# A change to a kernel

A Trainium2 kernel in raw Bass. Each change is traced through the code before it is run; then its result is given, and at the end why.

## The inputs

From the reference program:

~~~python
kernel_name = 'mk_xattn_ffn_d1_seqx_r4_57e658'
~~~

The reference program's inputs, by name, type and shape:

~~~text
x: float32 [4, 512, 256]
ctx_1024: float32 [4, 1601, 256]
L0_xattn_Wq: float32 [256, 256]
L0_xattn_bq: float32 [256]
L0_xattn_Wk: float32 [256, 256]
L0_xattn_bk: float32 [256]
L0_xattn_Wv: float32 [256, 256]
L0_xattn_bv: float32 [256]
L0_xattn_Wo: float32 [256, 256]
L0_xattn_bo: float32 [256]
L0_ffn_gate_w: float32 [8, 256]
L0_ffn_w_up: float32 [8, 768, 256]
L0_ffn_w_down: float32 [8, 256, 384]
L0_ffn_sg_gate: float32 [384, 256]
L0_ffn_sg_up: float32 [384, 256]
L0_ffn_sg_down: float32 [256, 384]
~~~

## The kernel

This version passes the check below. Parts that the changes do not touch are left out, as marked.

~~~python
from contextlib import ExitStack
import concourse.bass as bass
from concourse import mybir
P = 128
F32 = mybir.dt.float32
F32R = mybir.dt.float32r
BF16 = mybir.dt.bfloat16
I32 = mybir.dt.int32
ALU = mybir.AluOpType
ACT = mybir.ActivationFunctionType
AX = mybir.AxisListType
NUM_HEADS = 16
# ... lines 13 to 15 left out
DMA = 16
def build(nc, x, ctxT, wqT, bq, wkT, bk, wvT, bv, woT, bo, gwT, wupT, wdnT, sgT, suT, sdT, out):
    B, S, D = x.shape
    H = NUM_HEADS
    DK = D // H
    HG = P // 32
    NG = H // HG
    HH = P // DK
    C = D // P
    QT = S // P
    N = B * S
    T = N // P
    E = gwT.shape[1]
    HALF = sgT.shape[1]
# ... lines 30 to 34 left out
    NJ = TOP_K * T
    NCOL = 2
    NX = 4
    WHO = 2 * TOP_K
    SUM_OF = [t % 2 for t in range(NT)]
    SUMS = [[SUM_OF[:t].count(i) for t in range(NT + 1)] for i in range(2)]
    SCALE = float(DK) ** -0.5
    Q_PART = (0, 0, 1, 1, 0, 2)
    K_PART = (0, 1, 0, 1, 2, 0)
    ROWS = DK * len(Q_PART)
    assert S == 512 and D == 256 and H == 2 * HH and ROWS == 96
    with ExitStack() as ctx:
        def sb(name, shape, dt=F32):
            return ctx.enter_context(nc.sbuf_tensor(name, shape, dt))
        def sem(name):
            return ctx.enter_context(nc.semaphore(name))
        xn_d = nc.dram_tensor("normed_rows", (N + P, D + WHO), F32, kind="Internal").ap()
        acc = [nc.dram_tensor(f"sum_rows{i}", (N + P, D), F32, kind="Internal").ap() for i in range(2)]
        A = ctx.enter_context(nc.psum_tensor("set_a", [P, 4, 512], F32))
        Bk = ctx.enter_context(nc.psum_tensor("set_b", [P, 4, 512], F32))
        pv_bank = Bk[:, 3, :]
        xs_all = sb("x_res", [P, T, D])
        with nc.sbuf_tensor("w_down", [P, M, E * D], F32) as wdn:
            pass
        wdn_lo = sb("w_down_lo", [P, M, E * D], F32R)
        wsg = sb("w_sg", [P, C, HALF])
        wsu = sb("w_su", [P, C, HALF])
        wsd = sb("w_sd", [P, M, D])
# ... lines 63 to 75 left out
        mean = sb("mean", [P, T])
        rstd = sb("rstd", [P, T])
# ... lines 78 to 114 left out
        qstack = part(2 * HH * S // 2).bitcast(BF16).rearrange("p (a h n) -> p a h n", a=2, h=HH)
        kstack = part(2 * HH * S // 2).bitcast(BF16).rearrange("p (a h n) -> p a h n", a=2, h=HH)
        val = part(2 * S).rearrange("p (a n) -> p a n", a=2)
        rem = part(2 * S).rearrange("p (a n) -> p a n", a=2)
        parts = part(2 * 3 * S // 2).bitcast(BF16).rearrange("p (a i n) -> p a i n", a=2, i=3)
# ... lines 120 to 122 left out
        mrows = part(S // 2).bitcast(BF16)
        vaug = part(QT * H * 32).rearrange("p (k h w) -> p k h w", k=QT, h=H)
# ... lines 125 to 133 left out
        bo_bc = part(D)
# ... lines 135 to 137 left out
        zeros = part(D + WHO)
        xs = [attn, attnT.rearrange("p c (k d) -> p (c k) d", d=D)]
# ... lines 140 to 180 left out
        ld_k, ld_q, ld_ctx, ld_v, ld_o, ld_cv, ld_moe, ld_up = (sem(n) for n in
            ("ld_k", "ld_q", "ld_ctx", "ld_v", "ld_o", "ld_cv", "ld_moe", "ld_up"))
        consts, pads, fills, pad_rows = sem("consts"), sem("pads"), sem("fills"), sem("pad_rows")
        xn_stored, acc_zeroed = sem("xn_stored"), sem("acc_zeroed")
        st_done, ln_step, std_ready, xs_ready = sem("st_done"), sem("ln_step"), sem("std_ready"), sem("xs_ready")
        mean_done = sem("mean_done")
        val_ready, part1_ready, rem_ready, part2_ready, parts_ready = (sem(n) for n in
            ("val_ready", "part1_ready", "rem_ready", "part2_ready", "parts_ready"))
        rows_in = [sem(f"rows_in{g}") for g in range(NG)]
        mpart_step, mparts_ready, max_in = (sem(n) for n in
            ("mpart_step", "mparts_ready", "max_in"))
        bo_added = sem("bo_added")
        pv_full, pv_free = sem("pv_full"), sem("pv_free")
        a_full, a_free, b_full, b_free = sem("a_full"), sem("a_free"), sem("b_full"), sem("b_free")
# ... lines 195 to 212 left out
        def heads_in_pair(k):
            return max(2, min(HG, 1024 // ((k + 1) * P)) & ~1)
        def heads_in_bank(k):
            return 1 if k < 2 else min(HG, 512 // (S - k * P))
        R_JOBS = [(k, h, heads_in_pair(k)) for k in range(QT - 1, -1, -1) for h in range(0, HG, heads_in_pair(k))]
        A_GRP = len(R_JOBS)
        A_PRO = 3 + 2 * A_GRP
        A_PER = NG * A_GRP + 2 + 2 + 1 + 1
        A_ALL = A_PRO + B * A_PER - 2 * A_GRP - 3
        S_JOBS = [(k, h, heads_in_bank(k)) for k in range(QT) for h in range(0, HG, heads_in_bank(k))]
        S_N = len(S_JOBS)
        B_SLOT = S_N + 1
        SLOT = [("R", 0), ("PV", 0), ("R", 1), ("PV", 1), ("R", 2),
                ("S", 0), ("R", 3), ("S", 1), ("R", 4), ("S", 2), ("S", 3), ("R", 5), ("S", 4), ("S", 5),
                ("S", 6), ("S", 7), ("PV", 2), ("PV", 3), ("S", 8), ("MAX", 0), ("S", 9), ("S", 10)]
        LOGITS_IN = [A[:, 0, :], A[:, 1, :], pv_bank, A[:, 0, :]]
        assert A_ALL % 2 == 0
        MAX_AT = 9
        assert [n for kind, n in SLOT if kind == "R"] == list(range(A_GRP))
# ... lines 232 to 238 stand in the diff
        B_LAST = B_ATT + B * B_PER - B_SLOT - 1 - NA
        B_LN2 = [B_LAST, B_LAST + C, B_LAST + 2 * C + NA, B_LAST + 3 * C + NA]
        assert B == 4
        assert A_PER % 2 == 0 and B_PER % 3 == 0 and B_SLOT % 3 == 0
        def bank(par):
            return Bk[:, (par - B) % 3, :]
# ... lines 245 to 251 left out
        def down_piece(w, i):
            return w[:, i // 2, i % 2 * E * D // 2:(i % 2 + 1) * E * D // 2]
        block = ctx.enter_context(nc.Block())
        @block.sync
        def _(sp):
            x_t = x.rearrange("b (k p) d -> b p k d", p=P)
            def load_x(b):
                sp.dma_start(xs_all[:, b * QT:(b + 1) * QT, :], x_t[b]).then_inc(ld_x[b], DMA)
            def load_ctx(b, done):
                sp.dma_start(cT[:, :, b * S:(b + 1) * S],
                             ctxT[b].rearrange("(c p) n -> p c n", p=P)[:, :, 0:S]).then_inc(done, DMA)
            load_x(0)
            sp.dma_start(wk, wkT.rearrange("(c p) n -> p c n", p=P)).then_inc(ld_k, DMA)
            load_ctx(0, ld_k)
# ... lines 266 to 297 stand in the diff
                n_b = B_ATT + b * B_PER
                if not final:
                    sp.wait_ge(a_full, A_PRO + b * A_PER - 1)
                    sp.dma_start(cV, ctxT[bass.ds(b + 1, 1)].rearrange("o (c p) n -> p (o c) n", p=P)[:, :, 0:S]
# ... lines 302 to 313 stand in the diff
                        sp.dma_start(rows[0:N].rearrange("(t p) d -> p t d", p=P),
                                     zeros[:, 0:D].rearrange("p (o d) -> p o d", o=1).to_broadcast([P, T, D])
# ... lines 316 to 330 stand in the diff
            def rows_of(dram, b):
                return dram[b * S:(b + 1) * S, 0:D].rearrange("(k p) d -> p k d", p=P)
            for b in range(B - 1):
                sp.wait_ge(xs_ready, B + b + 1)
                sp.dma_start(rows_of(xn_d, b), xn2[:, b * QT:(b + 1) * QT, :]).then_inc(xn_stored, DMA)
            sp.wait_ge(a_free, A_ALL)
            sp.wait_ge(pad_rows, DMA)
            sp.wait_ge(acc_zeroed, 2 * DMA)
            for c in range(C):
                sp.dma_start(wup[:, c, :], wupT[c * P:(c + 1) * P]).then_inc(ld_up, DMA)
            sp.wait_ge(who_ready, TOP_K)
            sp.dma_start(xn_d[0:N, D:D + WHO].rearrange("(t p) i -> p t i", p=P), who).then_inc(who_stored, DMA)
            sp.wait_ge(e_up, NT)
            for i in (1, 0):
                sp.wait_ge(added[i], DMA * SUMS[i][NT])
                for b in range(B):
                    sp.dma_start(y_sum[i][:, b * QT:(b + 1) * QT, :], rows_of(acc[i], b)).then_inc(y_in[i][b], DMA)
            sp.wait_ge(stored, DMA * 2 * B)
        @block.gpsimd
        def _(pool):
# ... lines 351 to 359 left out
            pool.wait_ge(pads, 5)
            g.affine_select(out=identb[:], in_=identb[:], compare_op=ALU.not_equal, fill=1.0, base=0,
                            pattern=[[-1, P]], channel_multiplier=1).then_inc(consts, 1)
            g.affine_select(out=maskb[:], in_=maskb[:], compare_op=ALU.is_ge, fill=MASKED, base=0,
                            pattern=[[-1, P]], channel_multiplier=1).then_inc(consts, 1)
# ... lines 365 to 381 stand in the diff
            def remainders(u):
                for a in range(2):
                    pool_turn(part1_ready, 2 * u + a + 1)
                    g.tensor_tensor(rem[:, a, :], val[:, a, :], parts[:, a, 0, :], ALU.subtract).then_inc(rem_ready, 1)
            def part3(u):
                for a in range(2):
                    pool_turn(part2_ready, 2 * u + a + 1)
                    g.tensor_tensor(parts[:, a, 2, :], rem[:, a, :], parts[:, a, 1, :],
                                    ALU.subtract).then_inc(parts_ready, 1)
            def mask_group(n, last=False, split=None):
                if split is not None:
                    remainders(split)
                for k in range(QT):
                    if k == 2 and split is not None:
                        part3(split)
                    jobs = sum(job[0] <= k for job in S_JOBS)
                    pool_turn(b_free, n + jobs + (1 if jobs > MAX_AT and not last else 0))
# ... lines 399 to 410 stand in the diff
            g.iota(io8, [[0, T], [1, E]], base=E, channel_multiplier=0,
                   allow_small_or_imprecise_dtypes=True).then_inc(rconsts, 1)
            g.iota(k128, [[0, E], [P, T]], base=0, channel_multiplier=0,
                   allow_small_or_imprecise_dtypes=True).then_inc(rconsts, 1)
            g.iota(tio, [[1, NT], [0, E]], base=0, channel_multiplier=0,
# ... lines 416 to 420 left out
            def count(dst, pattern, base, per_partition):
                g.iota(dst, pattern, base=base, channel_multiplier=per_partition,
                       allow_small_or_imprecise_dtypes=True).then_inc(rconsts, 1)
            count(io_slot, [[1, P]], 0, 0)
            count(io_tile, [[1, NT]], 0, 0)
            count(row_of, [[0, TOP_K], [P, T]], -N, 0)
            count(io_p, [[0, 1]], 0, 1)
            count(io_np, [[0, 1]], N, 1)
# ... lines 429 to 433 left out
            def rows_in_tile(t):
                g.indirect_dma_start(e_x[:, t % NX, :], None, xn_d,
                                     bass.IndirectOffsetOnAxis(token_of[:, t:t + 1], 0)).then_inc(e_in[t % NX], DMA)
            def add_rows(t):
# ... lines 438 to 441 left out
                g.indirect_dma_start(acc[i], bass.IndirectOffsetOnAxis(token_of[:, t:t + 1], 0),
                                     e_y[:, t % 2, :], None, compute_op=ALU.add).then_inc(added[i], DMA)
# ... lines 444 to 454 left out
        def _(pe):
            mm, tr = nc.tensor.matmul, nc.tensor.transpose
            def ln_transposes(b):
                pe.wait_ge(xs_ready, b + 1)
                for c in range(C):
                    for j in range(QT):
                        last = tr(Bk[:, 2 * LN_PAIR[b] + c, j * P:(j + 1) * P],
                                  xs[b % 2][:, j, c * P:(c + 1) * P], ident[:])
                last.then_inc(b_full, 1)
            def rowmax_scores(g, j, n, par):
                pe.wait_ge(a_free, n - 1)
                k, h0, heads = R_JOBS[j]
                w = (k + 1) * P
                in_bank = heads // 2 if k else HG
                for i in range(heads):
                    h = g % 2 * HG + h0 + i
                    dst = pair(A, par)[:, i // in_bank, i % in_bank * w:(i % in_bank + 1) * w]
# ... lines 472 to 474 left out
                last.then_inc(a_full, 1)
            def maxima(n, par, g_count, first=False):
                pe.wait_ge(mparts_ready, g_count)
                if not first:
                    pe.wait_ge(b_free, n - 2)
                for k in range(QT):
                    last = mm(bank(par)[0:3 * HG, k * P:(k + 1) * P],
                              mparts[:, k].rearrange("p i h -> p (i h)"), identb[:], start=True, stop=True)
                last.then_inc(b_full, 1)
            def scoresT(g, j, n, par):
                pe.wait_ge(b_free, n - 2)
                k, h0, heads = S_JOBS[j]
# ... lines 487 to 491 left out
                last.then_inc(b_full, 1)
            def probs_v(g, count, k):
                if k == 0:
                    pe.wait_ge(pv_free, count)
                pe.wait_ge(p_masked, count * QT + k + 1)
                for h in range(HG):
                    last = mm(pv_bank[32 * h:32 * h + 32, k * P:S], vaug[:, k, HG * g + h, :],
# ... lines 499 to 501 left out
            def project_v(n, par, b, src=cV, tiles=range(QT)):
                if tiles[0] == 0:
                    pe.wait_ge(a_free, n - 1)
                    if src is cV:
                        pe.wait_ge(ld_cv, DMA * b)
                for k in tiles:
                    for c in range(C):
                        last = mm(pair(A, par)[:, k // 2, (k % 2) * D:(k % 2 + 1) * D],
                                  src[:, c, k * P:(k + 1) * P], wv[:, c, :], start=c == 0, stop=c == C - 1)
                if tiles[-1] == QT - 1:
                    last.then_inc(a_full, 1)
            def project(par, a, half, b):
                w, src = ((wq, xnT), (wk, cT))[a]
                for c in range(C):
# ... lines 516 to 543 stand in the diff
                     pv=True):
                at = 0
                if projection:
                    projection(*rows)
                    at = 1
                if wait_rows:
                    pe.wait_ge(*wait_rows)
                for kind, j in SLOT:
                    if kind == "R" and rows:
                        rowmax_scores((g + 1) % NG, j, rows[0] + at + j, rows[1] + at + j)
                    elif kind == "PV" and pv:
                        probs_v((g - 1) % NG, count - 1, j)
                    elif kind == "S":
                        if j == 0:
                            pe.wait_ge(max_in, DMA * (count + 1))
                        skip = 1 if rows and j >= MAX_AT else 0
                        scoresT(g, j, n_b + j + skip, par_b + j + skip)
                    elif kind == "MAX" and rows:
                        maxima(n_b + MAX_AT, par_b + MAX_AT, count + 2)
            pe.wait_ge(b_free, B_GRP0)
            slot(0, 0, B_GRP0, B_GRP0, (3 + A_GRP, 3 + A_GRP), wait_rows=(rows_in[1], DMA * 12), pv=False)
            pe.wait_ge(a_free, A_PRO)
            def ln2_transposes(b):
                pe.wait_ge(xs_ready, B + b + 1)
                for c in range(C):
                    n = B_LN2[b] + c
                    pe.wait_ge(b_free, n - 2)
                    for j in range(QT):
                        last = tr(bank(n)[:, j * P:(j + 1) * P], xn2[:, b * QT + j, c * P:(c + 1) * P], ident[:])
                    last.then_inc(b_full, 1)
            def logits(b):
# ... lines 575 to 578 left out
                pe.wait_ge(b_free, B_LN2[b] + C)
# ... lines 580 to 589 left out
            def batch(b, final):
                n_a, par_a = A_PRO + b * A_PER, A_PRO
                n_b, par_b = B_ATT + b * B_PER, B_ATT
                count = b * NG
                def next_half(half):
                    def projection(n, par):
                        pe.wait_ge(a_free, n - 1)
                        project(par, 0, half, b + 1)
                        project(par, 1, half, b + 1).then_inc(a_full, 1)
                    return None if final else projection
                for g in range(1, NG):
                    wait_rows = ((rows_in[g + 1], DMA * 12 * (b + 1)) if g + 1 < NG else
                                 (rows_in[0], DMA * 12 * (b + 2)) if not final else None)
                    projection = next_half(g // 2) if g != 2 else None
                    rows = None if final and g == 3 else (n_a, par_a)
                    slot(g, count + g, n_b, par_b, rows, projection, wait_rows)
                    if rows is not None:
                        jobs = A_GRP + (projection is not None)
                        n_a, par_a = n_a + jobs, par_a + jobs
                        n_b, par_b = n_b + 1, par_b + 1
                    n_b, par_b = n_b + S_N, par_b + S_N
                if final:
# ... lines 612 to 614 left out
                    n_b, par_b = n_b + C, par_b + C
                else:
                    slot(0, count + NG, n_b, par_b, (n_a, par_a), wait_rows=(rows_in[1], DMA * 12 * (b + 2)))
                    n_a, par_a = n_a + A_GRP, par_a + A_GRP
                    n_b, par_b = n_b + B_SLOT, par_b + B_SLOT
                pe.wait_ge(pv_free, count + NG)
                for i in range(2):
# ... lines 622 to 626 left out
                    last.then_inc(a_full, 1)
# ... lines 628 to 630 left out
                else:
                    ln2_transposes(1)
                    n_b, par_b = n_b + C, par_b + C
                pe.wait_ge(a_free, n_a)
                for tiles in A_TILES:
                    pe.wait_ge(b_free, n_b - 2)
# ... lines 637 to 639 left out
                    last.then_inc(b_full, 1)
                    n_b, par_b = n_b + 1, par_b + 1
# ... lines 642 to 647 left out
                pe.wait_ge(b_free, n_b)
# ... lines 649 to 652 left out
                last.then_inc(a_full, 1)
# ... lines 654 to 717 left out
            def up(t, a, e):
                pe.wait_ge(e_xTr, t + 1)
                for i in range(2):
                    for c in range(C):
                        cols = bass.ds(e * (2 * HALF) + i * HALF, HALF)
                        dst = A[:, 2 * a + i, 0:HALF]
# ... lines 724 to 734 left out
            def down(t, a, e):
# ... lines 736 to 738 left out
                dst = Bk[:, 2, 0:D]
# ... lines 740 to 750 left out
            first = [expert(t) for t in range(3)]
# ... lines 752 to 786 left out
        def _(act):
            copy = lambda o, i: nc.scalar.activation(o, i, ACT.Copy)
# ... lines 789 to 792 left out
            def part1(u, n, moved=None):
                if moved is not None:
                    groups, count = moved
                    for g in groups:
                        act.wait_ge(rows_in[g], DMA * 12 * count)
                for a in range(2):
                    act.wait_ge(*((val_ready, u + 1), (a_free, n + 1))[a])
                    copy(parts[:, a, 0, :], val[:, a, :]).then_inc(part1_ready, 1)
            def part2(u):
                for a in range(2):
                    act.wait_ge(rem_ready, 2 * u + a + 1)
                    copy(parts[:, a, 1, :], rem[:, a, :]).then_inc(part2_ready, 1)
# ... lines 805 to 829 stand in the diff
                                         ACT.Exp).then_inc(b_free, 1)
                    n, par = n + 1, par + 1
                    if split is not None and (k, h + heads) == (1, HG):
                        part2(split)
                    if j in down:
                        down_hi(down[j])
                return n, par
            def ln2_copies(b):
                for c in range(C):
                    n = B_LN2[b] + c
                    act.wait_ge(b_full, n + 1)
                    copy(xn2T[:, c, b * S:(b + 1) * S], bank(n)).then_inc(b_free, 1)
            def p_v(g, count):
                act.wait_ge(pv_full, count + 1)
                copy(oT[:, g, :], pv_bank).then_inc(pv_free, 1)
            def batch(b, final):
                n, par = B_ATT + b * B_PER, B_ATT
                n_a = A_PRO + b * A_PER
                count = b * NG
                for g in range(1, NG):
                    u = None
# ... lines 851 to 857 stand in the diff
                    p_v(NG - 1, count + NG - 1)
                    ln2_copies(0)
# ... lines 860 to 876 stand in the diff
            def logits_copy(b):
                act.wait_ge(lt_full, b + 1)
                copy(lgT[b], LOGITS_IN[b][0:E, :]).then_inc(lt_read, 1)
            ln2_copies(2)
            logits_copy(0)
            logits_copy(1)
            deviations(3, T - QT, T)
            logits_copy(2)
            act.wait_ge(xs_ready, 2 * B)
            nc.scalar.dma_start(xn_d[(B - 1) * S:N, 0:D].rearrange("(k p) d -> p k d", p=P),
                                xn2[:, (B - 1) * QT:T, :]).then_inc(xn_stored, DMA)
# ... lines 888 to 895 left out
            def hi_parts(pieces):
                for i in pieces:
                    copy(piece(wup_hi, i), piece(wup, i)).then_inc(up_hi, 1)
# ... lines 899 to 920 left out
            def hidden_t(t, a):
                act.wait_ge(e_ht, t + 1)
                copy(e_hT_hi[:, a], Bk[:, 1, 0:M * P].rearrange("p (c n) -> p c n", c=M)).then_inc(e_hThi, 1)
# ... lines 924 to 947 left out
            for c in range(2 * B):
# ... lines 949 to 953 left out
                nc.scalar.dma_start(o_t[:, two, :], xs_all[:, two, :]).then_inc(stored, DMA)
        @block.vector
        def _(dve):
            v = nc.vector
            def moments(i, lo, hi, seen):
                me, mo, qe, qo = (stats[:, lo:hi, k] for k in (1, 4, 2, 5))
                mean_, a, c = mean[:, lo:hi], st_a[:, lo:hi], st_c[:, lo:hi]
                dve.wait_ge(st_done, seen)
                v.tensor_tensor(mean_, me, mo, ALU.add).then_inc(ln_step, 1)
                v.tensor_tensor(c, qe, qo, ALU.add).then_inc(ln_step, 1)
                v.tensor_tensor(a, me, mo, ALU.subtract).then_inc(ln_step, 1)
                dve.wait_ge(ln_step, 5 * i + 3)
                v.scalar_tensor_tensor(out=a, in0=a, scalar=0.25, in1=a, op0=ALU.mult,
                                       op1=ALU.mult).then_inc(ln_step, 1)
                v.tensor_scalar(mean_, mean_, 0.5, None, ALU.mult).then_inc(mean_done, 1)
                v.tensor_scalar(c, c, 1.0 / D, EPS, ALU.mult, ALU.add).then_inc(mean_done, 1)
                dve.wait_ge(ln_step, 5 * i + 4)
                dve.wait_ge(mean_done, 3 * i + 2)
                v.tensor_tensor(a, a, c, ALU.add).then_inc(ln_step, 1)
                dve.wait_ge(std_ready, i + 1)
                v.reciprocal(rstd[:, lo:hi], std[:, lo:hi]).then_inc(mean_done, 1)
                dve.wait_ge(mean_done, 3 * i + 3)
            def normalised(b, dst):
                for j in range(QT):
                    t = b * QT + j
                    last = v.tensor_scalar(dst(j), xs_all[:, bass.ds(t, 1), :], mean[:, bass.ds(t, 1)],
                                           rstd[:, bass.ds(t, 1)], ALU.subtract, ALU.mult)
                return last
            def statistics(b):
                dve.wait_ge(ld_x[b], DMA)
                for j in range(QT):
                    v.bn_stats(stats[:, b * QT + j, :], xs_all[:, b * QT + j, :]).then_inc(st_done, 1)
            def values(n, half, par):
                dve.wait_ge(a_full, n + 1)
                for a, (bias, scale) in enumerate(((bqc, SCALE), (bkc, 1.0))):
                    last = v.tensor_scalar(val[:, a, :], pair(A, par)[:, a, :], bias[:, half:half + 1], scale,
                                           ALU.add, ALU.mult)
                    last.then_inc(a_free if a else val_ready, 1)
            def remainders(u):
                for a in range(2):
                    dve.wait_ge(part1_ready, 2 * u + a + 1)
                    v.tensor_tensor(rem[:, a, :], val[:, a, :], parts[:, a, 0, :], ALU.subtract).then_inc(rem_ready, 1)
            def part3(u):
                for a in range(2):
                    dve.wait_ge(part2_ready, 2 * u + a + 1)
                    last = v.tensor_tensor(parts[:, a, 2, :], rem[:, a, :], parts[:, a, 1, :], ALU.subtract)
                    last.then_inc(parts_ready, 1)
            statistics(0)
# ... lines 1002 to 1011 stand in the diff
                bb = bv_bc.rearrange("p (o h i) -> p o h i", o=1, h=H).to_broadcast([P, QT, H, DK])
                v.tensor_tensor(vaug[:, :, :, 0:DK], vv, bb, ALU.add).then_inc(a_free, 1)
# ... lines 1014 to 1023 stand in the diff
                if k:
                    src = pair(A, par)[:, :, 0:heads // 2 * (k + 1) * P].rearrange("p a (h n) -> p a h n",
                                                                                 h=heads // 2)
                    dst = mneg[:, k, h:h + heads].rearrange("p (a h) -> p a h", a=2)
                else:
                    src = pair(A, par)[:, 0, :].rearrange("p (h n) -> p h n", h=HG)
                    dst = mneg[:, k, :]
                v.tensor_reduce(dst, src, AX.X, ALU.max, negate=True).then_inc(a_free, 1)
            def max_parts(n, g_count):
# ... lines 1033 to 1036 left out
                v.tensor_tensor(mrem, mneg, mparts[:, :, 0, :], ALU.subtract).then_inc(mpart_step, 1)
                dve.wait_ge(mpart_step, s0 + 2)
                v.tensor_copy(mparts[:, :, 1, :], mrem).then_inc(mpart_step, 1)
                dve.wait_ge(mpart_step, s0 + 3)
                v.tensor_tensor(mparts[:, :, 2, :], mrem, mparts[:, :, 1, :], ALU.subtract).then_inc(mparts_ready, 1)
            for g in range(2):
# ... lines 1043 to 1057 stand in the diff
                                ALU.subtract).then_inc(dn_lo, 1)
            def batch(b, final):
                n, par = A_PRO + b * A_PER, A_PRO
                for g in range(1, NG + 1):
                    splits = g in (1, 3) and not final
                    if final and g >= NG - 1:
# ... lines 1064 to 1070 left out
                    max_parts(n, b * NG + g + 2)
                if final:
                    for i in range(2 * M):
                        down_lo(i)
                    moments(2, 0, T - QT, 2 * T - QT)
                    normalised(0, ln2_row(0)).then_inc(xs_ready, 1)
                    normalised(1, ln2_row(1)).then_inc(xs_ready, 1)
                for i in range(2):
                    dve.wait_ge(a_full, n + 1)
                    o = pair(A, par).rearrange("p k (h w) -> p k h w", w=32)
                    rci = rc[:, 2 * i:2 * i + 2, :]
                    v.reciprocal(rci, o[:, :, :, DK]).then_inc(rc_ready, 1)
                    dve.wait_ge(rc_ready, 2 * b + i + 1)
                    v.tensor_tensor(attn[:, 2 * i:2 * i + 2, :].rearrange("p k (h i) -> p k h i", h=H),
                                    o[:, :, :, 0:DK],
                                    rci.rearrange("p k (h o) -> p k h o", o=1).to_broadcast([P, 2, H, DK]),
                                    ALU.mult).then_inc(a_free, 1)
                    n, par = n + 1, par + 1
                if not final:
                    add_v(n, par)
                    n, par = n + 1, par + 1
# ... lines 1092 to 1097 stand in the diff
                dve.wait_ge(a_free, n + 1)
                for j in range(QT):
                    v.bn_stats(stats[:, bass.ds(b * QT + j, 1), :],
# ... lines 1101 to 1107 stand in the diff
            moments(3, T - QT, T, 2 * T)
            normalised(3, ln2_row(3)).then_inc(xs_ready, 1)
            steps = [0]
            def link(ins):
                steps[0] += 1
                ins.then_inc(route, 1)
                dve.wait_ge(route, steps[0])
            def over_e(col):
                return col.rearrange("p (t o) -> p t o", o=1).to_broadcast([P, T, E])
# ... lines 1117 to 1120 left out
            def shared_h(b, m):
                dve.wait_ge(s_sg, b * M + m + 1)
                up_ = (A[:, 1, :], A[:, 3, :])[(b * M + m) % 2]
                v.tensor_tensor(sg[:, m, :], up_, sg[:, m, :], ALU.mult).then_inc(s_h, 1)
            def shared_y(b):
                dve.wait_ge(s_y, b + 1)
                rows = xs_all[:, bass.ds(b * QT, QT), :]
                v.tensor_tensor(rows, Bk[:, 2:4, :].rearrange("p a (k d) -> p (a k) d", k=2), rows,
                                ALU.add).then_inc(s_yfree, 1)
# ... lines 1130 to 1140 left out
            v.tensor_tensor(dl, m2, m1, ALU.subtract).then_inc(d_ready, 1)
            v.tensor_tensor(selb, oh1, oh2, ALU.add).then_inc(sel_ready, 1)
# ... lines 1143 to 1148 left out
            v.tensor_tensor(who[:, :, 1:2], ex.rearrange("p (t o) -> p t o", o=1), who[:, :, 0:1],
                            ALU.mult).then_inc(who_ready, 1)
# ... lines 1151 to 1192 left out
            def lo_part(i):
                dve.wait_ge(up_hi, i + 1)
                v.tensor_tensor(piece(wup_lo, i), piece(wup, i), piece(wup_hi, i), ALU.subtract).then_inc(up_lo, 1)
# ... lines 1196 to 1199 left out
            hot_slots(range(T + T // 2, NJ)).then_inc(hot_built, 1)
# ... lines 1201 to 1206 left out
            v.tensor_reduce(tok, lists, AX.X, ALU.add).then_inc(hot_read, 1)
            dve.wait_ge(hot_read, 1)
            v.tensor_scalar(token_of[:], tok, io_np, None, ALU.add).then_inc(lists_ready, 1)
# ... lines 1210 to 1215 left out
            def rows_lo(t, a):
                dve.wait_ge(e_xhi, t + 1)
                v.tensor_tensor(e_xT_lo[:, a], Bk[:, 0, 0:C * P].rearrange("p (c n) -> p c n", c=C),
                                e_xT_hi[:, a], ALU.subtract).then_inc(e_xTr, 1)
            def weights(t, x, first=False):
# ... lines 1221 to 1223 left out
                v.scalar_tensor_tensor(out=both, in0=e_x[:, x, D + TOP_K:D + WHO], scalar=expert_f[:, bass.ds(t, 1)],
                                       in1=e_x[:, x, D:D + TOP_K], op0=ALU.is_equal, op1=ALU.mult).then_inc(e_w2, 1)
                dve.wait_ge(e_w2, t + 1)
                v.tensor_reduce(weight_of[:, bass.ds(t, 1)], both, AX.X, ALU.add).then_inc(e_wr, 1)
            def hidden(t, a):
                dve.wait_ge(e_sgr, t + 1)
                v.tensor_tensor(e_h[:, a, :], A[:, 2 * a + 1, 0:HALF], e_sg[:, a, :], ALU.mult).then_inc(e_hr, 1)
            def hidden_lo(t, a):
                dve.wait_ge(e_hThi, t + 1)
                v.tensor_tensor(e_hT_lo[:, a], Bk[:, 1, 0:M * P].rearrange("p (c n) -> p c n", c=M),
                                e_hT_hi[:, a], ALU.subtract).then_inc(e_hTr, 1)
            def result(t, a, free=None):
# ... lines 1236 to 1238 left out
                v.tensor_scalar(e_y[:, a, :], Bk[:, 2, 0:D], weight_of[:, bass.ds(t, 1)], None,
                                ALU.mult).then_inc(e_yr, 1)
# ... lines 1241 to 1282 left out
            def add_sum(i, at, ready):
                dve.wait_ge(*ready)
                v.tensor_tensor(xs_all[:, at, :], xs_all[:, at, :], y_sum[i][:, at, :], ALU.add).then_inc(y_added, 1)
# ... lines 1286 to 1293 left out
            for i in range(2):
                dve.wait_ge(y_added, B + 2 * (B - 1) + i + 1)
                rows = xs_all[:, (B - 1) * QT + 2 * i:(B - 1) * QT + 2 * i + 2, :]
                v.tensor_tensor(rows, Bk[:, 2 + i, :].rearrange("p (k d) -> p k d", k=2), rows,
                                ALU.add).then_inc(s_yfree, 1)
# ... lines 1299 to 1329 left out
~~~

## The check

Each version is built for the chip and then run in the instruction-level simulator with its race detector on. The run must end, and the outputs must be finite and agree with the reference within bounds. A version can fail by a data race, a semaphore race, a deadlock, NaN or inf, wrong values, a read of memory that it has not written, or a refusal by the build. The simulator fills memory that was never written with NaN and refuses most reads of bytes that still belong to an earlier tile.

## Change 1, to the kernel above

~~~diff
--- before.py
+++ after.py
@@ -232,7 +232,7 @@
         assert [n for kind, n in SLOT if kind == "S"] == list(range(S_N))
         A_TILES = [range(i, min(i + 3, C * QT)) for i in range(0, C * QT, 3)]
         NA = len(A_TILES)
-        LN_JOB, LN_PAIR, MAX_0 = (0, 2, 3, 4), (0, 0, 1, 0), 1
+        LN_JOB, LN_PAIR, MAX_0 = (0, 1, 2, 3), (0, 0, 1, 0), 4
         B_GRP0 = B + 1
         B_ATT = B_GRP0 + B_SLOT
         B_PER = NG * B_SLOT + NA
@@ -266,32 +266,33 @@
             sp.dma_start(wq, wqT.rearrange("(c p) n -> p c n", p=P)).then_inc(ld_q, DMA)
             sp.dma_start(bqc, bq).then_inc(ld_q, DMA)
             sp.dma_start(bkc, bk).then_inc(ld_q, DMA)
-            load_x(1)
+            for b in range(1, B):
+                load_x(b)
             sp.dma_start(wv, wvT.rearrange("(c p) n -> p c n", p=P)).then_inc(ld_v, DMA)
             sp.dma_start(bv_bc, bv.partition_broadcast(P)).then_inc(ld_v, DMA)
-            for b in range(2, B):
-                load_x(b)
             for b in range(1, B):
                 load_ctx(b, ld_ctx)
             sp.dma_start(wo, woT.rearrange("(c p) n -> p c n", p=P)).then_inc(ld_o, DMA)
             sp.dma_start(bo_bc, bo.partition_broadcast(P)).then_inc(ld_o, DMA)
-            def stack(g, u):
+            def stack_part(g, u, a, part):
                 half, mine = g // 2, slice(g % 2 * 64, g % 2 * 64 + 64)
                 heads = slice(g % 2 * HG, g % 2 * HG + HG)
-                for part, made in enumerate((part1_ready, part2_ready, parts_ready)):
-                    for a, (dst, order) in enumerate(((qstack, Q_PART), (kstack, K_PART))):
-                        sp.wait_ge(made, 2 * u + a + 1)
-                        for j, part_of in enumerate(order):
-                            if part_of == part:
-                                sp.dma_start(dst[DK * j:DK * (j + 1), half, heads, :],
-                                             parts[mine, a, part, :]).then_inc(rows_in[g], DMA)
-            def max_rows(g, n):
-                sp.wait_ge(b_free, n + 1)
-                h = g % 2 * HG
-                sp.dma_start(qstack[ROWS:ROWS + 3, g // 2, h:h + HG, :], mrows[0:3 * HG, :]).then_inc(max_in, DMA)
-            stack(0, 0)
-            stack(1, 0)
-            max_rows(0, MAX_0)
+                dst, order = ((qstack, Q_PART), (kstack, K_PART))[a]
+                sp.wait_ge((part1_ready, part2_ready, parts_ready)[part], 2 * u + a + 1)
+                for j, part_of in enumerate(order):
+                    if part_of == part:
+                        sp.dma_start(dst[DK * j:DK * (j + 1), half, heads, :],
+                                     parts[mine, a, part, :]).then_inc(rows_in[g], DMA)
+            def stack(g, u):
+                for part in range(3):
+                    for a in range(2):
+                        stack_part(g, u, a, part)
+            stack_part(0, 0, 0, 0)
+            stack_part(0, 0, 1, 0)
+            for part in (1, 2):
+                stack_part(0, 0, 0, part)
+            for part in range(3):
+                stack_part(1, 0, 0, part)
             stack(2, 1)
             stack(3, 1)
             def batch(b, final):
@@ -302,12 +303,11 @@
                                  ).then_inc(ld_cv, DMA)
                 if not final:
                     stack(0, 2 * b + 2)
-                max_rows(2, n_b + MAX_AT)
                 if not final:
                     sp.wait_ge(b_full, n_b + B_SLOT)
                     stack(1, 2 * b + 2)
-                max_rows(3, n_b + B_SLOT + MAX_AT)
                 if final:
+                    sp.wait_ge(max_in, DMA * NG * B)
                     for w, w_dram in ((wsg, sgT), (wsu, suT), (wsd, sdT), (gw, gwT)):
                         sp.dma_start(w[:], w_dram.rearrange("(c p) n -> p c n", p=P)).then_inc(ld_moe, DMA)
                     for rows in acc:
@@ -316,15 +316,12 @@
                                      ).then_inc(acc_zeroed, DMA)
                 else:
                     stack(2, 2 * b + 3)
-                    max_rows(0, n_b + 2 * B_SLOT + MAX_AT)
                     sp.wait_ge(b_full, n_b + 3 * B_SLOT)
                     stack(3, 2 * b + 3)
-                    max_rows(1, n_b + 3 * B_SLOT + MAX_AT)
                     sp.dma_start(wdn[:, bass.ds(b, 1), :], wdnT[bass.ds(b * P, P)].rearrange("p (o n) -> p o n", o=1)
                                  ).then_inc(ld_dn, DMA)
             sp.wait_ge(fills, 3)
             sp.dma_start(xn_d[N:N + P, :], zeros).then_inc(pad_rows, DMA)
-            max_rows(1, B_GRP0 + MAX_AT)
             with sp.Fori(0, B - 1) as b:
                 batch(b, False)
             batch(B - 1, True)
@@ -365,17 +362,25 @@
             g.affine_select(out=beforeb[:], in_=beforeb[:], compare_op=ALU.is_ge, fill=1.0, base=0,
                             pattern=[[-1, P]], channel_multiplier=1).then_inc(consts, 1)
             pool.wait_ge(consts, 4)
+            pool.wait_ge(xs_ready, 1)
+            g.memset(vaug, 1.0).then_inc(fills, 1)
+            g.memset(zeros, 0.0).then_inc(fills, 1)
             g.memset(kstack[ROWS:P], 1.0).then_inc(fills, 1)
-            pool.wait_ge(fills, 1)
-            g.memset(zeros, 0.0).then_inc(fills, 1)
-            g.memset(vaug, 1.0).then_inc(fills, 1)
             g.memset(credit[:, 0:1], 0.0).then_inc(s_yfree, 1)
             g.memset(credit[:, 1:2], 0.0).then_inc(e_yr, 1)
-            pool.wait_ge(ld_o, DMA * 2)
-            pool.wait_ge(xs_ready, B)
-            g.tensor_tensor(xs_all[:], xs_all[:],
-                            bo_bc.rearrange("p (o d) -> p o d", o=1).to_broadcast([P, T, D]),
-                            ALU.add).then_inc(bo_added, 1)
+            pool.wait_ge(mean_done, 6)
+            for b in range(1, B):
+                if b > 1:
+                    pool.wait_ge(b_full, LN_JOB[b - 2] + 1)
+                for j in range(QT):
+                    t = b * QT + j
+                    last = g.tensor_scalar(xs[b % 2][:, j:j + 1, :], xs_all[:, t:t + 1, :], mean[:, t:t + 1],
+                                           rstd[:, t:t + 1], ALU.subtract, ALU.mult)
+                last.then_inc(xs_ready, 1)
+            def add_bo(b):
+                rows = xs_all[:, bass.ds(b * QT, QT), :]
+                g.tensor_tensor(rows, rows, bo_bc.rearrange("p (o d) -> p o d", o=1).to_broadcast([P, QT, D]),
+                                ALU.add).then_inc(bo_added, 1)
             def pool_turn(signal, count):
                 pool.wait_ge(signal, count)
                 pool.sem_inc(pool_turns)
@@ -399,12 +404,20 @@
                     diag = pT[k][:, :, 0:P]
                     g.affine_select(out=diag, in_=diag, compare_op=ALU.is_ge, fill=0.0, base=0,
                                     pattern=[[0, HG], [1, P]], channel_multiplier=-1).then_inc(p_masked, 1)
+            remainders(1)
+            part3(1)
             mask_group(B_GRP0)
+            pool.wait_ge(ld_o, DMA * 2)
+            pool.wait_ge(xs_ready, B)
             with pool.Fori(0, B - 1) as b:
                 for s in range(NG):
                     mask_group(B_ATT + b * B_PER + s * B_SLOT, split={0: 2 * b + 2, 2: 2 * b + 3}.get(s))
+                    if s == 1:
+                        add_bo(b)
             for s in range(NG - 1):
                 mask_group(B_ATT + (B - 1) * B_PER + s * B_SLOT, last=s == NG - 2)
+                if s == 1:
+                    add_bo(B - 1)
             pool.wait_ge(a_free, A_ALL)
             g.iota(io, [[0, T], [1, E]], base=0, channel_multiplier=0,
                    allow_small_or_imprecise_dtypes=True).then_inc(rconsts, 1)
@@ -516,28 +529,30 @@
                     last = mm(pair(A, par)[:, a, :], w[:, c, half * P:(half + 1) * P],
                               src[:, c, bass.ds(b * S, S)], start=c == 0, stop=c == C - 1)
                 return last
-            pe.wait_ge(ld_k, 2 * DMA)
-            for half in range(2):
-                project(half, 1, half, 0)
             pe.wait_ge(consts, 1)
             ln_transposes(0)
+            pe.wait_ge(ld_k, 2 * DMA)
+            project(0, 1, 0, 0)
             pe.wait_ge(b_free, 1)
             pe.wait_ge(ld_q, 3 * DMA)
-            for half in range(2):
-                project(half, 0, half, 0).then_inc(a_full, 1)
+            project(0, 0, 0, 0).then_inc(a_full, 1)
+            project(1, 1, 1, 0)
+            project(1, 0, 1, 0).then_inc(a_full, 1)
             pe.wait_ge(ld_v, DMA * 2)
             project_v(2, 2, 0, cT)
             pe.wait_ge(consts, 4)
-            pe.wait_ge(fills, 3)
             pe.wait_ge(rows_in[0], DMA * 12)
             for j in range(A_GRP):
                 rowmax_scores(0, j, 3 + j, 3 + j)
-            maxima(MAX_0, B + 2, 1, first=True)
-            ln_transposes(1)
-            pe.wait_ge(b_free, MAX_0 + 1)
-            ln_transposes(2)
+                if j == 1:
+                    ln_transposes(1)
+                if j == 3:
+                    ln_transposes(2)
             pe.wait_ge(b_free, LN_JOB[1] + 1)
             ln_transposes(3)
+            pe.wait_ge(b_free, LN_JOB[2] + 1)
+            maxima(MAX_0, B + 2, 1, first=True)
+            pe.wait_ge(fills, 3)
             pe.wait_ge(ld_ctx, DMA * (B - 1))
             pe.wait_ge(ld_o, DMA * 2)
             def slot(g, count, n_b, par_b, rows=None, projection=None, wait_rows=None,
@@ -805,25 +820,43 @@
             def ln_copy(b):
                 act.wait_ge(b_full, LN_JOB[b] + 1)
                 copy(xnT[:, :, b * S:(b + 1) * S], pair(Bk, LN_PAIR[b])).then_inc(b_free, 1)
+            def stack_keys(g, kinds):
+                mine, heads = slice(g * 64, g * 64 + 64), slice(g * HG, g * HG + HG)
+                for part in kinds:
+                    act.wait_ge((part1_ready, part2_ready, parts_ready)[part], 2)
+                    for j, part_of in enumerate(K_PART):
+                        if part_of == part:
+                            nc.scalar.dma_start(kstack[DK * j:DK * (j + 1), 0, heads, :],
+                                                parts[mine, 1, part, :]).then_inc(rows_in[g], DMA)
+            def max_rows(n, par, g):
+                act.wait_ge(b_full, n + 1)
+                copy(mrows[0:3 * HG, :], bank(par)[0:3 * HG, :]).then_inc(b_free, 1)
+                act.wait_ge(b_free, n + 1)
+                h = g % 2 * HG
+                nc.scalar.dma_start(qstack[ROWS:ROWS + 3, g // 2, h:h + HG, :], mrows[0:3 * HG, :]
+                                    ).then_inc(max_in, DMA)
             ln_copy(0)
             part1(0, 0)
             part2(0)
+            stack_keys(0, (1, 2))
             deviations(1, QT, T)
+            stack_keys(1, (0, 1, 2))
+            ln_copy(1)
             part1(1, 1, ((0, 1), 1))
+            ln_copy(2)
             part2(1)
-            def max_rows(n, par):
-                act.wait_ge(b_full, n + 1)
-                copy(mrows[0:3 * HG, :], bank(par)[0:3 * HG, :]).then_inc(b_free, 1)
+            ln_copy(3)
+            max_rows(MAX_0, B + 2, 0)
             def down_hi(i):
                 if i == 0:
                     act.wait_ge(ld_dn, DMA * M)
                 copy(down_piece(wdn_hi, i), down_piece(wdn, i)).then_inc(dn_hi, 1)
-            def exps(n, par, pv=None, rows=True, split=None, down={}):
+            def exps(n, par, pv=None, rows=None, split=None, down={}):
                 for j, (k, h, heads) in enumerate(S_JOBS):
                     if pv and j == MAX_AT:
                         p_v(*pv)
-                    if rows and j == MAX_AT:
-                        max_rows(n, par)
+                    if rows is not None and j == MAX_AT:
+                        max_rows(n, par, rows)
                         n, par = n + 1, par + 1
                     act.wait_ge(b_full, n + 1)
                     nc.scalar.activation(pT[k][:, h:h + heads, :], bank(par)[:, 0:heads * (S - k * P)],
@@ -851,7 +884,8 @@
                     if g != 2 and not final:
                         u, job = (2 * b + 2, n_a) if g == 1 else (2 * b + 3, n_a + 2 * A_GRP + 1)
                         part1(u, job, ((2, 3), b + 1) if g == 1 else ((0, 1), b + 2))
-                    n, par = exps(n, par, (g - 1, count + g - 1), not (final and g == NG - 1), u,
+                    n, par = exps(n, par, (g - 1, count + g - 1),
+                                  None if final and g == NG - 1 else (g + 1) % NG, u,
                                   {3: 2 * g - 2, 7: 2 * g - 1} if final else {})
                 if final:
                     deviations(2, 0, T - QT)
@@ -860,17 +894,14 @@
                     ln2_copies(1)
                     n, par = n + 2 * C, par + 2 * C
                 else:
-                    n, par = exps(n, par, (NG - 1, count + NG - 1))
+                    n, par = exps(n, par, (NG - 1, count + NG - 1), 1)
                 for tiles in A_TILES:
                     act.wait_ge(b_full, n + 1)
                     w = len(tiles) * P
                     copy(attnT.rearrange("p c n -> p (c n)")[:, tiles[0] * P:tiles[0] * P + w],
                          bank(par)[:, 0:w]).then_inc(b_free, 1)
                     n, par = n + 1, par + 1
-            max_rows(MAX_0, B + 2)
-            for b in range(1, B):
-                ln_copy(b)
-            exps(B_GRP0, B_GRP0)
+            exps(B_GRP0, B_GRP0, None, 1)
             with act.Fori(0, B - 1) as b:
                 batch(b, False)
             batch(B - 1, True)
@@ -1002,10 +1033,13 @@
             moments(0, 0, QT, QT)
             normalised(0, lambda j: xs[0][:, j:j + 1, :]).then_inc(xs_ready, 1)
             statistics(1)
+            statistics(2)
             values(0, 0, 0)
             remainders(0)
             part3(0)
             values(1, 1, 1)
+            statistics(3)
+            moments(1, QT, T, T)
             def add_v(n, par):
                 dve.wait_ge(a_full, n + 1)
                 vv = pair(A, par).rearrange("p a (k h i) -> p (a k) h i", k=2, h=H)
@@ -1014,10 +1048,6 @@
             dve.wait_ge(fills, 3)
             dve.wait_ge(ld_v, DMA * 2)
             add_v(2, 2)
-            for b in range(2, B):
-                statistics(b)
-            moments(1, QT, T, T)
-            normalised(1, lambda j: xs[1][:, j:j + 1, :]).then_inc(xs_ready, 1)
             def rowmax(j, n, par):
                 k, h, heads = R_JOBS[j]
                 dve.wait_ge(a_full, n + 1)
@@ -1043,15 +1073,7 @@
                 for j in range(A_GRP):
                     n = 3 + g * A_GRP + j
                     rowmax(j, n, n)
-                    if g == 0 and j == 1:
-                        remainders(1)
-                    if g == 0 and j == 3:
-                        part3(1)
                 max_parts(3 + (g + 1) * A_GRP, g + 1)
-                if g == 0:
-                    for b in range(2, B):
-                        dve.wait_ge(b_full, LN_JOB[b - 2] + 1)
-                        normalised(b, lambda j: xs[b % 2][:, j:j + 1, :]).then_inc(xs_ready, 1)
             def down_lo(i):
                 dve.wait_ge(dn_hi, i + 1)
                 v.tensor_tensor(down_piece(wdn_lo, i), down_piece(wdn, i), down_piece(wdn_hi, i),
@@ -1092,6 +1114,7 @@
                 if final:
                     normalised(2, ln2_row(2)).then_inc(xs_ready, 1)
                 dve.wait_ge(a_full, n + 1)
+                dve.wait_ge(bo_added, b + 1)
                 rows = xs_all[:, bass.ds(b * QT, QT), :]
                 v.tensor_tensor(rows, pair(A, par).rearrange("p a (k d) -> p (a k) d", k=2), rows,
                                 ALU.add).then_inc(a_free, 1)
@@ -1101,7 +1124,6 @@
                                xs_all[:, bass.ds(b * QT + j, 1), :]).then_inc(st_done, 1)
             def ln2_row(b):
                 return lambda j: xn2[:, b * QT + j:b * QT + j + 1, 0:D]
-            dve.wait_ge(bo_added, 1)
             with dve.Fori(0, B - 1) as b:
                 batch(b, False)
             batch(B - 1, True)
~~~

### Trace

1. Hunks in order.
- `LN_JOB` becomes (0,1,2,3) and `MAX_0` becomes 4; these set the `b_full`/`b_free` numbering.
- SP: x loads come earlier. The prologue `stack` is split into `stack_part`. `max_rows` DMAs leave SP. A `max_in` wait is added in the final batch.
- Pool: waits on `xs_ready` 1, reorders the memsets, drops `pool.wait_ge(fills, 1)`. It takes over normalising batches 1 to 3 into `xs`, plus `remainders(1)` and `part3(1)`. The `bo` add becomes per batch.
- PE: prologue reordered. `fills` 3 moves after `maxima`.
- ACT: gains `stack_keys` DMAs into `kstack` and the `mrows` DMA into `qstack[96:99]`. `ln_copy(1..3)` come earlier.
- DVE: `statistics` and `moments(1)` come earlier. `bo_added` is waited per batch.

2. B jobs in the prologue. PE order: `ln_transposes(0..3)`, then `maxima`, so `b_full` reaches 1,2,3,4,5. ACT order: `ln_copy(0..3)` waits for `b_full` 1..4, and `max_rows(4,…)` waits for 5. The total is 5 = `B_GRP0`.
Banks:
- ln0 uses 0,1 and ln1 uses 0,1. PE passed `b_free` 1 before ln1.
- ln2 uses 2,3, for the first time.
- ln3 uses 0,1 after `b_free` `LN_JOB[1]+1` = 2.
- `maxima` uses `bank(6)` = bank 2, after `b_free` 3, which is `ln_copy(2)`.
Each reuse has its wait.

3. `xs` on Pool. b=1 writes `xs[1]`. b=2 writes `xs[0]` after `b_full` 1, and b=3 writes `xs[1]` after `b_full` 2. `mean_done` 6 is the reciprocal of `moments(1)`, with increments 4, 5, 6 in order. DVE gives `xs_ready` 1 and Pool waits for it before giving 2, 3, 4, so the count has one order. The operands are SBUF, fp32, with [P,1] pointers. The lines of `pair` and `deviations` are left out.

4. Is there a cycle in the prologue?
- DVE: `values(0)`, `remainders(0)`, `part3(0)` (`parts_ready` 2), `values(1)`, `statistics(3)`, then `moments(1)`, which needs `std_ready` 2.
- ACT: `stack_keys(0,(1,2))` needs `parts_ready` 2, then `deviations(1)` runs. DVE supplies `ln_step` before its own `std_ready` wait.
- PE: `rowmax_scores` j=0 needs `a_free` 2 from `values(1)`. j=1 needs 3 from `add_v`, which follows `moments(1)` and `fills` 3. Pool gives `fills` 3 before its `mean_done` wait.
- ln1 needs `xs_ready` 2. `ln_copy(1)` follows, then `part1(1)`, which needs `rows_in[0]` and `rows_in[1]`, both fed only by u=0 parts.
- Pool b=3 needs `b_full` 2, then `remainders(1)` needs `part1(1)`.
- ACT `ln_copy(2)` needs ln2, issued after j=3, which needs `a_free` 5 from DVE `rowmax` alone.
- `part2(1)` needs `rem_ready` 3 and 4 from Pool.
The chain runs forward throughout.

5. DMA counts. Each of `Q_PART` and `K_PART` has 6 DMAs.
- `rows_in[0]`: SP q part 0 gives 3, k part 0 gives 3, q parts 1,2 give 3, ACT k parts 1,2 give 3. That is 12.
- `rows_in[1]`: SP q gives 6, ACT k gives 6. That is 12.
The waits are for the full 192. Later increments to `rows_in[0]` need `part1_ready` 5, behind ACT's `rows_in` waits and behind the slot in which PE passed its own. ACT's `stack_keys` waits for 2 = 2u+a+1 with a=1, which matches the index read.

6. `values(1)` overwrites `val` after DVE's `remainders(0)`, and `rem_ready` depends on `part1_ready`, so ACT's reads are done. Pool's `remainders(1)` writes `rem` after `part1_ready` 3, which is later on ACT than `part2(0)`. `part1(1)` itself waits on `rows_in`, whose DMAs followed `part3(0)`. `rem_ready` 1,2 and `parts_ready` 1,2 come from DVE, and 3,4 from Pool behind that same chain. `pool_turn` is called three more times in pairs, four calls in all on a recount (2 in `remainders`, 2 in `part3`); any consumer of `pool_turns` is in lines left out.

7. `mrows` and `max_in` on ACT. The copy increments `b_free` to n+1, and ACT waits for n+1 before the DMA reads `mrows`. Does the next copy overwrite `mrows` before the DMA ends? The next copy waits on `b_full` for `maxima` at slot job 9. That is after `pe.wait_ge(max_in, DMA*(count+1))` at S0 of the same slot, so the DMA is complete. The same chain keeps one DMA in flight on `max_in`.
Count: 2 in the prologue, 4 in each of 3 batches, 2 in the final batch (g=1,2), giving 16 = `NG*B`. SP's new wait of 256 is reachable.
Groups: prologue 0,1, then 2,3,0,1, as SP had them.
The write into `qstack[96:99, g//2]` follows a `b_full` from a later slot than the last read of that group.

8. Waits lost by SP. These are the `b_free` waits inside `max_rows`.
- `stack(0,2b+2)` had none before it.
- `stack(1,2b+2)` waits on `b_full` n_b+12, by which PE is past slot 0's reads of group 1? Group 1's scores run in slot g=1, jobs n_b to n_b+11, so `b_full` n_b+12 covers them.
- `stack(2,2b+3)` overwrites group 2, read in slot g=2. It waits on `part1_ready` for u=2b+3, issued on ACT at g=3 after all exps of g=2, so those matmuls are done.
- `stack(3,…)` waits on `b_full` n_b+36, the end of slot g=3.
- The `wdn` load lost the wait for n_b+46 and now follows `stack(3)`. `wdn` is allocated and freed at once, so it shares its bytes with `wdn_lo`, allocated next; some users of `wdn_lo` are in lines left out.
- `pad_rows` keeps `fills` 3.
- The final batch's loads wait on `max_in` 256, which is later than the old `b_free` wait.

9. Pool memsets. `vaug`, `zeros` and `kstack[96:128]` are issued with no wait between them. The old code had one wait after the first. They are separate parts and every consumer waits for 3. `kstack[96:]` is first read after `pe.wait_ge(fills, 3)` if the row-max matmuls read only rows 0:96; those operands are left out. The DMAs write rows 0:96, which are disjoint from the memset.

10. `add_bo(b)` writes `xs_all` batch b on Pool. Earlier readers:
- Pool's normalise, covered by `xs_ready` 4.
- DVE `bn_stats`, covered by `mean_done` 6.
- `normalised(0)`, covered by `xs_ready` 1.
`bo_bc` is covered by `ld_o`. DVE waits for `bo_added` b+1 before its add. `add_bo` runs at s=1 of the batch, ahead of that point, and in the final batch s=1 exists in `range(3)`. Is `bo_bc` still live then? It precedes `a_free` `A_ALL`.

11. No printed line gives a race, a count mismatch or a cycle. The riskiest new accesses are Pool's writes to `xs`, closed by `pool.wait_ge(b_full, LN_JOB[b - 2] + 1)`, and the reuse of `mrows`, closed by PE's `max_in` wait. The open points are `wdn` overlap and the row-max operands, with a data race the likeliest form if either bites. The version is expected to pass.

Verdict before the run: it passes the check (chance of passing: 66 in 100).

### Result

The version failed with a data race.

~~~text
RaceCondition: Serialization hazard (Pool instruction with Q7 core 6 writing SBUF partitions 96-111 then Pool instruction with Q7 core 0 writing SBUF partitions 96-111): the earlier instruction is Pool instruction #16 and engine Pool is only synchronized with Pool instructions through #14 when the current instruction issues; two Q7 cores both reading, or both writing, the same 16 SBUF partitions at the same time can corrupt data and hang the Pool engine (seen on trn2 hardware). Make the Pool engine wait for the earlier instruction's completion before it issues the current one.
Earlier instruction:
I-314 :  PL Memset out=[dt.float32@attention_set+35196:[[35840, 128], [1, 260]]] mode=Const constant=0  update:S[fills]++1
Current instruction:
I-315 :  PL Memset out=[dt.bfloat16@attention_set+6916096:[[71680, 32], [1, 8192]]] mode=Const constant=16256  update:S[fills]++1
~~~

## Trying a fix

The message names Pool #16, `g.memset(zeros, 0.0)` over 128 partitions, where core 6 serves 96-111, and then `g.memset(kstack[ROWS:P], 1.0)` over 32 partitions. With `ROWS` = 96, cores counted from the start partition put core 0 on 96-111. Pool is synchronized only through #14, so neither `vaug` nor `zeros` is known complete. Change 1 moved the `kstack` fill last and removed `pool.wait_ge(fills, 1)`; step 9 judged disjoint bytes sufficient, but the hazard concerns cores. A repair needs `fills` 2 before the `kstack` fill. The same slip follows it: the `credit` fills, likely spanning all partitions, return 96-111 to core 6, so `fills` 3 is needed there. Waits at both core changes keep the new order, with `vaug` first.

~~~diff
--- before.py
+++ after.py
@@ -366,5 +366,7 @@
             g.memset(vaug, 1.0).then_inc(fills, 1)
             g.memset(zeros, 0.0).then_inc(fills, 1)
+            pool.wait_ge(fills, 2)
             g.memset(kstack[ROWS:P], 1.0).then_inc(fills, 1)
+            pool.wait_ge(fills, 3)
             g.memset(credit[:, 0:1], 0.0).then_inc(s_yfree, 1)
             g.memset(credit[:, 1:2], 0.0).then_inc(e_yr, 1)
~~~

The only increments that can precede the first wait are those of `vaug` and `zeros`, so count 2 means both fills ended. Count 3 adds the `kstack` fill before any later Pool work changes the cores again. Both waits are fed by earlier Pool instructions and cannot close a cycle, and no total changes. The remaining risk is a second fault hidden by this early stop, in the moved normalisation, the ACT DMAs or the left-out users of `pool_turns`. Chance of passing: 84 in 100.

The patched version passed the check.

The run confirms the reported pair: with both waits the patched version passed the simulator, though it was not run on a chip. The patch cures the fault and keeps `vaug` first. It gives up the overlap of the `kstack` fill with its Pool neighbours. The try's "A repair needs `fills` 2 before the `kstack` fill" holds only for the new order: the passing kernel issued the `kstack` fill first and waited for `fills` 1 after it. The `fills` 3 wait was not run alone, and its cause rests on a guess at the partitions of `credit`, whose allocation is left out. The code shows no other place that has to be mended.

## Why change 1 failed

The deciding rule comes from the message: two Q7 cores must not both read, or both write, the same 16 partitions at once, even where the bytes are disjoint. In the passing kernel the `kstack` memset stood between `pool.wait_ge(consts, 4)` and `pool.wait_ge(fills, 1)`, so its Pool neighbours were ordered on both sides.

The Trainium skill's "GPSIMD Engine Reference" agrees that consecutive Pool instructions do not hold the cores together, and warns of stale reads. The message says that two cores on the same 16 partitions can corrupt data and hang the Pool engine, as seen on trn2 hardware.

The trace in hindsight. Step 9 reached the lines and closed them wrongly: "They are separate parts and every consumer waits for 3." It assumed that Pool memsets conflict only through shared bytes. It noted "The old code had one wait after the first" without asking what that wait separated. The diff shows that the first was `g.memset(kstack[ROWS:P], 1.0)`, whose start partition is 96.

Step 11's "No printed line gives a race, a count mismatch or a cycle" is false as to the race: the three memsets and the dropped wait are all printed in the diff.

Step 8's "`stack(0,2b+2)` had none before it" is false: `max_rows(1, …)` and its `b_free` wait preceded it on SP, before the loop or at the end of the previous trip. The open points of step 11, the `wdn` load and the row-max operands, stand unchanged in the patched version, which passed the simulator.

To carry over. When a change reorders GpSimd instructions or drops a Pool wait on Pool's own semaphore, compare the start partitions of its operands with those of every earlier Pool instruction not yet known complete. The cores are counted from an operand's start partition, so operands with different starts can put two cores on the same 16 partitions, as starts of 0 and 96 do here. Where both write those partitions, or both read them, the later instruction must wait for the earlier one's completion, even when the bytes are disjoint. Memsets that share no partitions do not meet this hazard.
